# A change to a kernel

A Trainium2 kernel in raw Bass. Each change is traced through the code before it is run; then its result is given, and at the end why.

## The inputs

From the reference program:

~~~python
kernel_name = 'mk_flamingo_gated_d4_seqx_r8_c030b7'
~~~

The reference program's inputs, by name, type and shape:

~~~text
x: float32 [4, 256, 256]
ctx_512: float32 [4, 256, 64]
g_xattn: float32 [4]
g_ffn: float32 [4]
L0_xattn_W_k: float32 [64, 64]
L0_xattn_b_k: float32 [64]
L0_xattn_ln_gamma: float32 [256]
L0_xattn_ln_beta: float32 [256]
L0_ffn_gate_w: float32 [256, 8]
L0_ffn_gate_b: float32 [8]
L0_ffn_expert_w: float32 [8, 256, 256]
L0_ffn_expert_b: float32 [8, 256]
L1_xattn_Wq: float32 [256, 256]
L1_xattn_Wkv_expand: float32 [512, 64]
L1_xattn_Wout: float32 [256, 256]
L1_ffn_w_gate: float32 [1024, 256]
L1_ffn_w_up: float32 [1024, 256]
L1_ffn_w_down: float32 [256, 1024]
L2_xattn_Wq: float32 [64, 64]
L2_xattn_Wk: float32 [64, 64]
L2_xattn_gamma_raw: float32 []
L2_ffn_w12: float32 [8, 256, 256]
L2_ffn_w3: float32 [8, 256, 128]
L2_ffn_router_w: float32 [8, 256]
L2_ffn_expert_bias: float32 [8]
L2_ffn_sw1: float32 [1024, 256]
L2_ffn_sw2: float32 [1024, 256]
L2_ffn_sw3: float32 [256, 1024]
L3_ffn_W_router: float32 [8, 256]
L3_ffn_W_sgate: float32 [1, 256]
L3_ffn_Ws_gate_up: float32 [256, 1408]
L3_ffn_Ws_down: float32 [704, 256]
L3_ffn_We_gate_up: float32 [8, 256, 352]
L3_ffn_We_down: float32 [8, 176, 256]
~~~

## The kernel

This version passes the check below. Parts that the changes do not touch are left out, as marked.

~~~python
from contextlib import ExitStack
import concourse.bass as bass
from concourse import mybir
F32 = mybir.dt.float32
BF16 = mybir.dt.bfloat16
U32 = mybir.dt.uint32
ALU = mybir.AluOpType
ACT = mybir.ActivationFunctionType
X = mybir.AxisListType.X
P = 128
B, S, D, C = 4, 256, 256, 64
T = S // P
DC = D // P
W = T * D
E = 8
H_FFN = 1024
HC = H_FFN // P
# ... lines 18 to 20 left out
NH1, HD1 = 16, 16
NH3, KV3, HD3 = 32, 8, 8
G3 = NH3 // KV3
K1 = 6 * HD1
K3 = 6 * HD3
G1 = 4
M1 = G1 * (HD1 + 1)
QUAD, HALF = 32, 16
# ... lines 29 to 32 left out
BANK = 512
# ... lines 34 to 38 left out
class Signal:
    def __init__(self, sem, per=1, credit=0):
        self.sem, self.per, self.credit = sem, per, credit
    def count(self, n, k=None):
        return n * self.per + (self.per if k is None else k) + self.credit
    def free(self, n, k=0):
        return n * self.per + k + 1
class Fills:
    def __init__(self, filled, filled_before, slots, drained, drained_before, keys):
        self.filled, self.filled_before, self.slots = filled, filled_before, slots
# ... lines 49 to 53 left out
    def slot(self, i, key):
        return self.slots[self.place(i, key)]
    def drained(self, i, key):
        return self.banks_drained[self.place(i, key)]
    def empty(self, i, key):
        j, m = self.index[i, key], len(self.slots)
        return self.drained_before[j % m] + j // m
    def full(self, i, key):
        return self.filled_before + self.index[i, key] + 1
    def read(self, i, key):
        return self.empty(i, key) + 1
class Space:
    def __init__(self, tensor, at=0):
        self.tensor, self.at = tensor, at
    def take(self, n, dt=F32, parts=P):
        words = n if dt is F32 else (n + 1) // 2
        view = self.tensor[0:parts, self.at:self.at + words]
        self.at += words
        assert self.at <= self.tensor.shape[1], (self.at, self.tensor.shape)
        return view if dt is F32 else view.bitcast(dt)
def flamingo_gated(nc, x, ctx_512, g_xattn, g_ffn, W_k0, b_k0, ln_gamma, ln_beta, gate_w, gate_b, expert_w, expert_b,
                   Wq1, Wkv1, Wout1, w_gate, w_up, w_down, Wq2, Wk2, gamma_raw, w12, w3, router_w, expert_bias,
                   sw1, sw2, sw3, W_router, W_sgate, Ws_gate_up, Ws_down, We_gate_up, We_down, consts, out):
    with ExitStack() as ctx:
# ... lines 78 to 82 left out
        xs = sb("xs", [P, B, W])
# ... lines 84 to 86 left out
        ident, hadamard, iota8 = con[:, 0:P], con[:, P:2 * P], con[:, 4 * P:4 * P + E]
        conb = sb("conb", [P, 4 * P], BF16)
        identb, mask_q, mask_k, onesb = (conb[:, k * P:(k + 1) * P] for k in range(4))
        bias3 = sb("bias3", [P, E * D], BF16)
        small = Space(sb("small", [P, 1600]))
        graw, gt, gt0_half = small.take(8), small.take(8), small.take(1)
# ... lines 93 to 115 left out
        sp3 = Space(early)
# ... lines 117 to 137 left out
        def carve(*parts):
            made = []
            for s in range(2):
                sp = Space(arena[s])
                made.append([sp.take(*p) for p in parts])
            return [list(v) for v in zip(*made)]
        xn, xnT, cx, ctxT = carve((W,), (W,), (T * C,), (S, F32, C))
        base = (W + W + T * C + S,)
        _, kv0, kvT0, oT0, z0, e0 = carve(base, (T * C,), (S, F32, C), (S, F32, C), (T * S,), (T * S,))
        _, acc0, qkT, sim, work, th, aa = carve(base, (W,), (2 * S, F32, C), (T * S,), (T * S,), (T * S,), (T * S,))
        rexp = [shared[:, t * 2048:(t + 1) * 2048] for t in range(T)]
        _, qT1, kT1, nmax1, sh1, shT1, rec1 = carve(base, (NH1 * S, BF16), (NH1 * S, BF16), (T * NH1,),
# ... lines 150 to 152 left out
        ks1 = [sph.take(T * NH1 * (K1 + 2), BF16) for _ in range(2)]
        rest1 = [late[:, k * W:(k + 1) * W] for k in range(2)]
        sp1 = Space(late, 2 * W + 4 * C)
        vpad1 = [sp1.take(T * NH1 * M1) for _ in range(2)]
        xoT1 = [sp1.take(W) for _ in range(2)]
        pexp1 = [late[:, 12288 - (k + 1) * 768:12288 - k * 768] for k in range(2)]
# ... lines 159 to 171 stand in the diff
        sph = Space(shared)
        stacks3.append((sph.take(T * NH3 * 64, BF16), sph.take(T * KV3 * P, BF16)))
        stack3 = [stacks3[k] for k in (0, 0, 1, 0)]
        oT13 = [arena[s][:, base[0]:base[0] + 2 * BANK] for s in range(2)]
        _, xq, ha, hb, yqT = carve((2 * W,), (W, BF16), (T * H_FFN,), (T * H_FFN,), (T * H_FFN, BF16))
# ... lines 177 to 180 left out
        _, hsT2, hrT2 = carve(base, (HC * S,), (T * E * P,))
# ... lines 182 to 184 left out
        _, hsT3, hrT3 = carve(base, (SC3 * S,), (T * RC3 * P,))
# ... lines 186 to 195 left out
        filled = {g: sem("filled_" + g) for g in "ABC"}
        def sig(name, per=1, credit=0):
            return Signal(sem(name), per, credit)
        normed = {l: k * B for k, l in enumerate(("l0x", "l0f", "l1x", "l1f", "l2f", "l3x", "l3f"))}
        xn_ready = sig("xn_ready")
        cx_ready = {l: sig(f"{l}_cx_ready") for l in ("l0x", "l0f", "l1x")}
        l0_z_ready, l0_e_ready = sig("l0_z_ready"), sig("l0_e_ready")
        l0_pick_ready, rexp_free = sig("l0_pick_ready"), sig("rexp_free", T, 2)
        aa_ready, sim1_ready = sig("aa_ready"), sig("sim1_ready")
        q1_ready, k1_ready = ({l: sig(f"{l}_{n}") for l in ("l1x",)} for n in ("q1_ready", "k1_ready"))
        qparts_ready, kparts_ready = ({l: sig(f"{l}_{n}") for l in ("l1x", "l3x")}
                                      for n in ("qparts_ready", "kparts_ready"))
        vpad_ready = sem("vpad_ready")
# ... lines 209 to 215 stand in the diff
        lg3_ready, sc3_ready = sig("lg3_ready"), sig("sc3_ready")
        x_done = sig("x_done")
        with_credit = (rexp_free, pv_done["l1x"], pv_done["l3x"])
        counts, drains, loop_start = {g: 0 for g in "ABCV"}, [1] * 8, {}
        def plan(loop, turns, **groups):
            loop_start[loop] = list(drains)
            made = {}
            for g, (firsts, wide, keys) in groups.items():
                keys = keys if isinstance(keys, tuple) else (keys,) * turns
                keys = [(i, key) for i in range(turns) for key in keys[i]]
                made[g] = Fills(filled.get(g), counts[g], [psum[:, k * BANK:(k + wide) * BANK] for k in firsts],
                                [bank_drained[k] for k in firsts], [drains[k] for k in firsts], keys)
                counts[g] += len(keys)
                for j in range(len(keys)):
                    drains[firsts[j % len(firsts)]] += 1
            return made
        def streams(*stages):
            return [(k[0], s, *k[1:]) for stage in stages for s in range(2) for k in stage]
        pl = {}
        pl["prep0"] = plan("prep0", 1, A=([0, 1, 2], 1, [("w64",), ("xT", 0), ("xT", 1)]))
        pl["l0x"] = plan("l0x", TURNS, A=([0, 1, 2, 3, 4], 1, streams([("cT",)], [("kv",)], [("oT",)], [("sim",)], [("xT",)])))
        pl["l0f"] = plan("l0f", TURNS,
                         A=([6, 7], 1, streams([("gate",)], [("xT",)])),
                         B=([0, 1, 2, 3], 1, streams([("ex", t, k) for t in range(T) for k in range(E // 2)])),
                         C=([4, 5], 1, streams([("cT",)], [("qk",)], [("sim",)]) + [("AT", 0), ("AT", 1)]))
        pl["prep1"] = plan("prep1", 1, A=([0, 1, 2, 3], 1, [("wq",), ("wkv",), ("wout",)]))
        pl["l1x"] = plan("l1x", TURNS,
# ... lines 243 to 247 left out
                         B=([0, 2], 2, streams([("q",)], [("kv",)], [("sc", k) for k in range(NH1 // 2)])),
                         V=([6], 2, streams([("pv",)])))
        pl["prep1b"] = plan("prep1b", 1, A=([0, 1, 2, 3], 1, [("tern", w, k) for w in range(3) for k in range(2)]))
        pl["prep2a"] = plan("prep2a", 1, A=([0, 1, 2, 3], 1, [("sw", w, k) for w in range(3) for k in range(4)]))
        pl["l1f"] = plan("l1f", TURNS,
                         A=([6, 7], 1, streams([("qT",)], [("xT",)], [("yT", 0), ("yT", 1)], [("dn",)])),
                         B=([0, 1, 2, 3], 1, streams([(w, t, h) for t in range(T) for h in range(2) for w in "gu"])),
                         C=([4, 5], 1, streams([("hT", t, h) for t in range(T) for h in range(2)],
# ... lines 256 to 261 left out
        pl["l2f"] = plan("l2f", TURNS,
                         A=([6, 7], 1, (gated2(("xT", 0), ("xT", 1)), gated2())),
                         B=([0, 1, 2, 3], 1, streams([("sh", j) for j in range(HC)]
# ... lines 265 to 285 stand in the diff
            return f, wide, [(key, *place) for key, place in zip(column_keys(n), places)]
        FIRST_COLUMNS, FIRST_MAX = 10, 17
        def columns_beside(u):
            return [u - FIRST_COLUMNS] if 0 <= u - FIRST_COLUMNS < 6 else []
        def maxima_beside(u):
            n = 4 * HC - FIRST_MAX
            return range(max(0, u - FIRST_MAX) * 32 // n, max(0, u + 1 - FIRST_MAX) * 32 // n)
        pl["l3f"] = plan("l3f", TURNS,
# ... lines 294 to 296 left out
                         B=([0, 1, 2, 3], 1, streams([("sh", j) for j in range(SC3)]
                                                     + [("ro", t, k) for t in range(T) for k in range(E)])))
        def q3d(v, *dims):
            names = "abcd"[:len(dims)]
            return v.rearrange(f"p ({' '.join(names)}) -> p {' '.join(names)}", **dict(zip(names, dims)))
# ... lines 302 to 306 left out
        def _(sp):
# ... lines 308 to 338 left out
            sp.wait_ge(pl["l0f"]["B"].filled, pl["l0f"]["B"].full(TURNS - 1, ("ex", 1, T - 1, E // 2 - 1)))
            load(q3d(raw_sw[2], T, H_FFN), sw3.rearrange("(o p) i -> p o i", p=P), "sw3")
            f = pl["l1x"]["A"]
            for i in range(TURNS):
                for s in range(2):
                    sp.wait_ge(f.drained(i, ("shT", s)), f.read(i, ("shT", s)))
                    for r in range(2):
                        sp.dma_start(qT1[s][K1 + r:K1 + r + 1, :], shT1[s][r * NH1:(r + 1) * NH1, :])\
                          .then_inc(shift_in["l1x"].sem, 16)
            sp.wait_ge(pl["prep2a"]["A"].filled, pl["prep2a"]["A"].full(0, ("sw", 1, 3)))
            load(q3d(raw_w12, E * 2, D), w12.rearrange("e (h p) d -> p (e h) d", p=P), "w12")
            sp.wait_ge(pl["prep2a"]["A"].filled, pl["prep2a"]["A"].full(0, ("sw", 2, 3)))
# ... lines 351 to 354 left out
            sp.wait_ge(pl["l1f"]["A"].filled, pl["l1f"]["A"].full(TURNS - 1, ("dn", 1)))
            sp.wait_ge(pl["prep2b"]["A"].filled, pl["prep2b"]["A"].full(0, ("r",)))
            load(q3d(ws_gu, DC, 2 * H_S3), Ws_gate_up.rearrange("(c p) h -> p c h", p=P), "l3")
            load(q3d(ws_dn, SC3, D)[:, 0:SC3 - 1], Ws_down[0:(SC3 - 1) * P, :].rearrange("(j p) o -> p j o", p=P), "l3")
            load(q3d(ws_dn, SC3, D)[0:H_S3 - (SC3 - 1) * P, SC3 - 1], Ws_down[(SC3 - 1) * P:H_S3, :], "l3")
# ... lines 360 to 372 stand in the diff
                for s in range(2):
                    n = 2 * i + s
                    sp.wait_ge(x_done.sem, x_done.count(n))
                    sp.dma_start(out_v[n], q3d(xs[:, n, :], T, D)).then_inc(stored, 16)
            sp.wait_ge(stored, 16 * B)
        @block.gpsimd
        def _(pool):
# ... lines 380 to 389 left out
            pool.partition_all_reduce(wsums, wsum, P, bass.bass_isa.ReduceOp.add).then_inc(wsum_ready, 1)
# ... lines 391 to 439 left out
                pool.wait_ge(xn_ready.sem, xn_ready.count(normed["l3x"] + n))
# ... lines 441 to 448 left out
                pool.drain().then_inc(qparts_ready["l3x"].sem, 1)
# ... lines 450 to 463 left out
                pool.drain().then_inc(kparts_ready["l3x"].sem, 1)
            def value_parts(n):
# ... lines 466 to 468 left out
                pool.drain().then_inc(v_ready.sem, 1)
# ... lines 470 to 481 left out
            f, _, parts = columns_of(0)
# ... lines 483 to 486 left out
            pads(stacks3[1])
            key_parts(2)
            query_parts(2)
# ... lines 490 to 496 stand in the diff
            def banks_free(loop):
                for k in range(8):
                    pe.wait_ge(bank_drained[k], loop_start[loop][k])
            def turn(f, i, key, blocks, idn, dt=F32):
                pe.wait_ge(f.drained(i, key), f.empty(i, key))
                v = f.slot(i, key)
                v = v if dt is F32 else v.bitcast(dt)
                if blocks[0][2].shape[1] < P:
                    own_instruction(pe)
                for parts, at, src in blocks:
                    k = src.shape[0]
                    last = pe.transpose(v[0:parts, at:at + k], src, idn[0:k, 0:k])
                last.then_inc(f.filled, 1)
# ... lines 510 to 516 left out
            def next_turned(f, i):
                for s in range(2):
                    pe.wait_ge(f.drained(i, ("xT", s)), f.read(i, ("xT", s)))
# ... lines 520 to 616 left out
            def attention(layer, i, turn_columns, score_max, n_max, nshift, sh, score_exp, values, n_exp, token_blocks,
# ... lines 618 to 623 left out
                def tokens(s):
                    fv = pl[layer]["V"]
# ... lines 626 to 664 left out
                    pe.wait_ge(ready["l1x"].sem, ready["l1x"].count(2 * i + s))
# ... lines 666 to 671 left out
            def max1(i, s, k):
                pe.wait_ge(fa.drained(i, ("max", s, k)), fa.empty(i, ("max", s, k)))
                v = fa.slot(i, ("max", s, k))
                t, heads, nk = (0, range(4 * k, 4 * k + 4), P) if k < 4 else (1, range(2 * k - 8, 2 * k - 6), S)
# ... lines 676 to 691 left out
            def values1(i, s, m):
                pv, p = pl["l1x"]["V"].slot(i, ("pv", s)), pexp1[m % 2]
# ... lines 694 to 730 left out
                    pe.wait_ge(cx_ready["l1x"].sem, cx_ready["l1x"].count(2 * i + s))
# ... lines 732 to 828 left out
            def logits(f, i, s, wT, n):
                pe.wait_ge(f.drained(i, ("gate", s)), f.empty(i, ("gate", s)))
# ... lines 831 to 836 left out
            def shared_up(f, i, s, j, rows, gate_at, up_at, w_g, w_u, width):
                pe.wait_ge(f.drained(i, ("sh", s, j)), f.empty(i, ("sh", s, j)))
                v = f.slot(i, ("sh", s, j))
                for half, wT, at in ((0, w_g, gate_at), (1, w_u, up_at)):
                    for c in range(DC):
# ... lines 842 to 872 stand in the diff
                                   kT3[n][r:r + K3, j * S:(j + 1) * S], start=True, stop=True)
                mm.then_inc(f.filled, 1)
            def beside2(u):
# ... lines 876 to 882 stand in the diff
                for s in range(2):
                    logits(fa, i, s, r2T, E)
                def turn_hidden(s):
                    for t in range(T):
                        pe.wait_ge(fb.drained(i, ("ro", s, t, E // 2 - 1)), fb.read(i, ("ro", s, t, E // 2 - 1)))
# ... lines 888 to 890 left out
                for s in range(2):
# ... lines 892 to 897 left out
                    for t in range(T):
                        for k in range(E // 2):
                            if i == TURNS - 1:
                                beside2((2 * s + 1) * HC + t * E // 2 + k)
                            pe.wait_ge(fb.drained(i, ("ro", s, t, k)), fb.empty(i, ("ro", s, t, k)))
                            v = fb.slot(i, ("ro", s, t, k))
                            for c in range(DC):
                                at = c * E * 2 * H_R2 + k * BANK
                                mm = pe.matmul(v, xnT[s][:, c * S + t * P:c * S + (t + 1) * P], w12T[:, at:at + BANK],
                                               start=(c == 0), stop=(c == DC - 1))
                            mm.then_inc(fb.filled, 1)
                for s in range(2):
# ... lines 910 to 916 stand in the diff
                    v = fa.slot(i, ("dn", s))
                    pe.wait_ge(fb.drained(i, ("sh", s, HC - 1)), fb.read(i, ("sh", s, HC - 1)))
                    pe.wait_ge(fa.drained(i, ("hrT", s, 1, 0)), fa.read(i, ("hrT", s, 1, 0)))
                    pe.wait_ge(fa.drained(i, ("hrT", s, 1, 1)), fa.read(i, ("hrT", s, 1, 1)))
# ... lines 921 to 929 left out
                    if s == 0 and i < TURNS - 1:
                        turn_next("l2f", i)
# ... lines 932 to 1011 stand in the diff
            fa, fb = pl["l3f"]["A"], pl["l3f"]["B"]
            pe.wait_ge(ld["l3"], 16 * 6)
            for i in range(TURNS):
                for s in range(2):
                    logits(fa, i, s, r3T, E + 1)
                def turn_hidden(s):
                    for t in range(T):
                        pe.wait_ge(fb.drained(i, ("ro", s, t, E - 1)), fb.read(i, ("ro", s, t, E - 1)))
# ... lines 1020 to 1022 left out
                for s in range(2):
# ... lines 1024 to 1027 left out
                    for t in range(T):
                        for e in range(E):
                            pe.wait_ge(fb.drained(i, ("ro", s, t, e)), fb.empty(i, ("ro", s, t, e)))
# ... lines 1031 to 1061 left out
        def _(act):
# ... lines 1063 to 1096 left out
            for i in range(TURNS):
# ... lines 1098 to 1109 left out
                for s in range(2):
                    n = 2 * i + s
                    act.wait_ge(l0_pick_ready.sem, l0_pick_ready.count(n))
                    for t in range(T):
                        act.wait_ge(rexp_free.sem, rexp_free.free(n, t))
                        for k in range(E // 2):
                            act.wait_ge(fb.filled, fb.full(i, ("ex", s, t, k)))
                            v = fb.slot(i, ("ex", s, t, k))
                            for a in range(2):
                                e = 2 * k + a
                                last = act.activation(rexp[t][:, e * D:(e + 1) * D], v[:, a * D:(a + 1) * D], ACT.Relu,
                                                      scale=pick[s][:, t, e:e + 1])
# ... lines 1122 to 1127 left out
            def first_parts(places, src, hd, at, n):
                step = 1 if n < 3 else 2
                heads = src.rearrange("p (h k) -> p h k", k=hd)
# ... lines 1131 to 1139 left out
            for i in range(TURNS):
# ... lines 1141 to 1145 left out
                    first_parts(qv, v, HD1, 5, 1).then_inc(q1_ready["l1x"].sem, 1)
# ... lines 1147 to 1154 left out
                    last.then_inc(k1_ready["l1x"].sem, 1)
# ... lines 1156 to 1160 left out
                for s in range(2):
                    for m in range(NH1 // 2):
# ... lines 1163 to 1166 left out
                        act.wait_ge(pv_done["l1x"].sem, pv_done["l1x"].free(2 * i + s, m))
                        act.activation(q3d(pexp1[m % 2], 2, S + P), q3d(v, 2, BANK)[:, :, 0:S + P], ACT.Exp,
                                       scale=HD1 ** -0.5).then_inc(fb.drained(i, ("sc", s, m)), 1)
# ... lines 1170 to 1199 left out
            def move_columns3(n, part):
                f, wide, parts = columns_of(n)
                key, which, p = parts[part]
# ... lines 1203 to 1211 left out
            for i in range(TURNS):
# ... lines 1213 to 1221 left out
                for s in range(2):
                    for j in range(HC):
# ... lines 1224 to 1226 left out
                        act.wait_ge(fb.filled, fb.full(i, ("sh", s, j)))
                        v = fb.slot(i, ("sh", s, j))
                        act.activation(sg2[fb.place(i, ("sh", s, j))], v[:, 0:S], ACT.Silu).then_inc(sg2_ready.sem, 1)
                    if s == 1:
                        move_hidden(0)
                    for t in range(T):
                        for k in range(E // 2):
# ... lines 1234 to 1238 left out
                            act.activation(q3d(sg2[fb.place(i, ("ro", s, t, k))], 2, H_R2),
                                           q3d(v, 2, 2 * H_R2)[:, :, 0:H_R2], ACT.Silu).then_inc(sg2_ready.sem, 1)
                if i < TURNS - 1:
                    move_next(fa, i)
                move_hidden(1)
# ... lines 1244 to 1256 stand in the diff
                            move(fb, 0, key, xnT[key[1]], lambda v: v[:, 0:W])
            fa, fb = pl["l3f"]["A"], pl["l3f"]["B"]
            for i in range(TURNS):
                for s in range(2):
# ... lines 1261 to 1264 left out
                    act.activation(c4[s], c3[s], ACT.Exp, scale=-1.0).then_inc(sc3_ready.sem, 1)
# ... lines 1266 to 1270 left out
                for s in range(2):
                    for j in range(SC3):
                        act.wait_ge(fb.filled, fb.full(i, ("sh", s, j)))
# ... lines 1274 to 1287 left out
        def _(dve):
# ... lines 1289 to 1316 left out
            def norm_x(batches):
                rows = x_rows(batches)
                statistics(rows)
                one_over_root(EPS)
                for s in range(2):
                    for t in range(T):
                        last = normalised(s * T + t, xn[s][:, t * D:(t + 1) * D], rows[s * T + t])
                    last.then_inc(xn_ready.sem, 1)
# ... lines 1325 to 1479 left out
            def maxima(layer, i, s, n_max, reduce, nmax, hi, lo, shT, between=None):
                f = pl[layer]["A"]
                for k in range(n_max):
                    dst, heads = reduce(k)
# ... lines 1484 to 1497 left out
                dve.tensor_copy(shT, v[0:shT.shape[0], 0:S // 2].bitcast(BF16)).then_inc(f.drained(i, ("shT", s)), 1)
# ... lines 1499 to 1501 left out
                dve.tensor_copy(oT13[s][0:rows, :], f.slot(i, ("pv", s))[0:rows, :]).then_inc(f.drained(i, ("pv", s)), 1)
# ... lines 1503 to 1518 left out
            for i in range(TURNS):
# ... lines 1520 to 1527 left out
                    dve.wait_ge(q1_ready["l1x"].sem, q1_ready["l1x"].count(n))
# ... lines 1529 to 1533 left out
                    dve.wait_ge(k1_ready["l1x"].sem, k1_ready["l1x"].count(n))
# ... lines 1535 to 1539 left out
                        .then_inc(kparts_ready["l1x"].sem, 1)
# ... lines 1541 to 1546 left out
                for s in range(2):
                    turned_keys("l1x", i, s, 4, K1 + 2, kT1)
                    def reduce1(k):
                        nm = q3d(nmax1[s], T, NH1)
# ... lines 1551 to 1559 left out
                    sh = sh1[s].rearrange("p (t r h) -> p t r h", t=T, r=2)
# ... lines 1561 to 1603 left out
            def feed_forward1(i, last):
# ... lines 1605 to 1669 left out
                for s in range(2):
                    n = 2 * i + s
                    dve.scalar_tensor_tensor(xs[:, n, :], adj[:, n, :], keep_a, xs[:, n, :], ALU.mult, ALU.add)
                dve.drain()
            for i in range(TURNS - 1):
# ... lines 1675 to 1690 stand in the diff
                dve.drain()
                for t in range(T):
# ... lines 1693 to 1708 stand in the diff
                    dve.tensor_scalar(cw[s], lg[s], 1.0, None, ALU.add)
                    dve.drain()
                    dve.reciprocal(cw[s], cw[s])
                    dve.drain()
                    dve.tensor_tensor(lg[s], cw[s], ebias.unsqueeze(1).broadcast_to([P, T, E]), ALU.add)
# ... lines 1714 to 1727 left out
                for s in range(2):
                    n = 2 * i + s
                    for j in range(HC):
                        if i == TURNS - 1:
                            beside2(2 * s * HC + j)
                        dve.wait_ge(fb.filled, fb.full(i, ("sh", s, j)))
                        v = fb.slot(i, ("sh", s, j))
                        dve.wait_ge(sg2_ready.sem, sg2_ready.count(n, j + 1))
                        dve.tensor_tensor(hsT2[s][:, j * S:(j + 1) * S], v[:, S:2 * S], sg2[fb.place(i, ("sh", s, j))],
                                          ALU.mult).then_inc(fb.drained(i, ("sh", s, j)), 1)
                    for t in range(T):
                        if s == 1:
                            dve.wait_ge(fa.filled, fa.full(i, ("hrT", 0, t, 1)))
                        for k in range(E // 2):
# ... lines 1742 to 1745 left out
                            dve.wait_ge(sg2_ready.sem, sg2_ready.count(n, HC + t * E // 2 + k + 1))
# ... lines 1747 to 1749 left out
                                                                v[:, (2 * a + 1) * H_R2:(2 * a + 2) * H_R2], cw[s][:, t, e:e + 1],
                                                                sg[:, a * H_R2:(a + 1) * H_R2], ALU.mult, ALU.mult)
                            last.then_inc(fb.drained(i, ("ro", s, t, k)), 1)
# ... lines 1753 to 1804 stand in the diff
                    dve.wait_ge(fa.filled, fa.full(i, ("gate", s)))
                    v = fa.slot(i, ("gate", s))
                    v = q3d(v[:, 0:T * (E + 1)], T, E + 1)
# ... lines 1808 to 1810 left out
                    dve.tensor_reduce(c1[s], lg[s], X, ALU.max, negate=True).then_inc(lg3_ready.sem, 1)
# ... lines 1812 to 1863 left out
def kernel(**inputs):
# ... lines 1865 to 1879 left out
    row = _np.arange(P)
# ... lines 1881 to 1887 left out
~~~

## The check

Each version is built for the chip and then run in the instruction-level simulator with its race detector on. The run must end, and the outputs must be finite and agree with the reference within bounds. A version can fail by a data race, a semaphore race, a deadlock, NaN or inf, wrong values, a read of memory that it has not written, or a refusal by the build. The simulator fills memory that was never written with NaN and refuses most reads of bytes that still belong to an earlier tile.

## Change 1, to the kernel above

~~~diff
--- before.py
+++ after.py
@@ -159,13 +159,14 @@
         sp3 = Space(late)
         res3 = sp3.take(W)
         pexp3 = [sp3.take(2 * BANK) for _ in range(4)]
-        oT3 = [sp3.take(2 * BANK) for _ in range(2)]
+        oT3 = [sp3.take(BANK) for _ in range(2)]
+        rec3 = sp3.take(T * NH3 // 2)
         columns3 = [(adj[:].rearrange("p b k -> p (b k)"), bias3[:, :])]
         for at in (arena[0][:, base[0]:base[0] + 3072], arena[1][:, base[0]:base[0] + 3072], sp3.take(3072)):
             columns3.append((at[:, 0:2048], at[:, 2048:3072].bitcast(BF16)))
         qT3, kT3 = [q.bitcast(BF16) for q, k in columns3], [k for q, k in columns3]
-        _, _, vpad3, nmax3, sh3, shT3, rec3 = carve(base, (HC * S + T * E * P,), (T * KV3 * QUAD,), (T * NH3,),
-                                                    (T * 2 * NH3, BF16), (S, BF16, 2 * NH3), (T * NH3,))
+        _, _, vpad3, nmax3, sh3, shT3 = carve(base, (HC * S + T * E * P,), (T * KV3 * QUAD,), (T * NH3,),
+                                              (T * 2 * NH3, BF16), (2 * S, BF16, NH3))
         sph = Space(shared, 3072)
         stacks3 = [(sph.take(T * NH3 * 64, BF16), sph.take(T * KV3 * P, BF16))]
         split3 = sph.take(W)
@@ -209,7 +210,7 @@
         shift_ready = {l: sig(f"{l}_shift_ready") for l in ("l1x", "l3x")}
         shift_in = {"l1x": sig("l1x_shift_in", 32), "l3x": sig("l3x_shift_in", 64)}
         v_ready, tok_ready = sig("l3x_v_ready"), sig("l3x_tok_ready")
-        pv_done = {"l1x": sig("l1x_pv_done", NH1 // 2, 2), "l3x": sig("l3x_pv_done", KV3, 2)}
+        pv_done = {"l1x": sig("l1x_pv_done", NH1 // 2, 2), "l3x": sig("l3x_pv_done", KV3 // 2, 2)}
         xq_ready, y_ready = sig("xq_ready"), sig("y_ready", T)
         yq_ready = sig("yq_ready", T)
         sg2_ready, sg3_ready = sig("sg2_ready", HC + T * E // 2), sig("sg3_ready", SC3 + T * E)
@@ -265,21 +266,26 @@
                                                      + [("ro", t, k) for t in range(T) for k in range(E // 2)])))
         def column_keys(n):
             return [("col", n, part) for part in range(6 if n < 2 else 3)]
-        def max_keys(n):
-            return [("max", n, k) for k in range(32)] + [("shT", n)]
-        def score_keys(n):
+        UNITS = 2 * B
+        def max_keys(w):
+            return [("max", w, k) for k in range(16)]
+        def score_keys(w):
             made = []
-            for m in range(NH3 // 2):
-                made += [("sc", n, m)] + [key for at, key in inserts3[n] if at == m]
+            for m in range(8):
+                made += [("sc", w, m)] + [key for at, key in inserts3[w] if at == m]
             return made
-        inserts3 = [[(at, ("col", 2, part)) for part, at in enumerate((10, 12, 14))],
-                    [(at, ("col", 3, part)) for part, at in enumerate((4, 6, 8))], [], [(5, ("xT", 0)), (8, ("xT", 1))]]
-        pl["l3p"] = plan("l3p", 1, C=([4, 5], 1, column_keys(0) + max_keys(0) + column_keys(1)))
-        pl["l3x"] = plan("l3x", 1, A=([4, 5], 1, [key for n in range(1, B) for key in max_keys(n)]),
-                         B=([0, 2], 2, [key for n in range(B) for key in score_keys(n)]),
-                         V=([6], 2, [(name, n) for n in range(B) for name in ("pv", "tok")]))
-        def fills3(n):
-            return pl["l3p"]["C"] if n == 0 else pl["l3x"]["A"]
+        inserts3 = [[(6, ("col", 2, 0))], [(2, ("col", 2, 1)), (5, ("col", 2, 2))],
+                    [(2, ("col", 3, 0)), (5, ("col", 3, 1))], [(2, ("col", 3, 2))], [], [], [],
+                    [(4, ("xT", 0)), (6, ("xT", 1))]]
+        pl["l3p"] = plan("l3p", 1, C=([4, 5], 1, column_keys(0) + max_keys(0) + max_keys(1) + [("shT", 0), ("shT", 1)]
+                                      + column_keys(1)))
+        pl["l3x"] = plan("l3x", 1, A=([4, 5], 1, [key for w in range(2, UNITS) for key in max_keys(w) + [("shT", w)]]),
+                         B=([0, 2], 2, [key for w in range(UNITS) for key in score_keys(w)]),
+                         V=([6, 7], 1, [(name, w) for w in range(UNITS) for name in ("pv", "tok")]))
+        def fills3(w):
+            return pl["l3p"]["C"] if w < 2 else pl["l3x"]["A"]
+        def score_tile(w, k):
+            return k // 8, 4 * (w % 2) + k % 8 // 2, k % 2
         def columns_of(n):
             f, wide = (pl["l3p"]["C"], 1) if n < 2 else (pl["l3x"]["B"], 2)
             places = [(0, p) for p in range(4 // wide)] + [(1, p) for p in range(2 // wide)]
@@ -360,13 +366,14 @@
             for c in range(DC):
                 load(q3d(we_gu, DC, E, 2 * H_R3)[:, c], We_gate_up.rearrange("e (c p) h -> c p e h", p=P)[c], "l3")
             load(q3d(we_dn, RC3, D), We_down.rearrange("e i o -> (e i) o").rearrange("(j p) o -> p j o", p=P), "l3")
-            for n in range(B):
-                f = fills3(n)
-                sp.wait_ge(f.drained(0, ("shT", n)), f.read(0, ("shT", n)))
+            for w in range(UNITS):
+                f, n, b = fills3(w), w // 2, w % 2
+                sp.wait_ge(f.drained(0, ("shT", w)), f.read(0, ("shT", w)))
                 for r in range(2):
                     for par in range(2):
-                        row, src = 64 * par + K3 + r, (2 * r + par) * (NH3 // 2)
-                        sp.dma_start(qT3[n][row:row + 1, :], shT3[n % 2][src:src + NH3 // 2, :])\
+                        row, src = 64 * par + K3 + r, (2 * r + par) * (NH3 // 4)
+                        sp.dma_start(qT3[n][row:row + 1, b * 8 * S:(b + 1) * 8 * S],
+                                     shT3[n % 2][src:src + NH3 // 4, b * S:(b + 1) * S])\
                           .then_inc(shift_in["l3x"].sem, 16)
             out_v = out.rearrange("b (t p) d -> b p t d", p=P)
             for i in range(TURNS):
@@ -490,7 +497,7 @@
             key_parts(3)
             query_parts(3)
             for n in range(2, B):
-                pool.wait_ge(pv_done["l3x"].sem, pv_done["l3x"].count(n - 2))
+                pool.wait_ge(pv_done["l3x"].sem, pv_done["l3x"].count(2 * n - 3))
                 value_parts(n)
         @block.tensor
         def _(pe):
@@ -842,31 +849,38 @@
                         mm = pe.matmul(v[0:rows, half * S:(half + 1) * S], wT[:, c * width + at:c * width + at + rows],
                                        xnT[s][:, c * S:(c + 1) * S], start=(c == 0), stop=(c == DC - 1))
                 mm.then_inc(f.filled, 1)
-            def turn_columns3(n, part):
+            def turn_columns3(n, part, between=None):
                 f, wide, parts = columns_of(n)
                 key, which, p = parts[part]
                 ready = (qparts_ready, kparts_ready)[which]["l3x"]
                 pe.wait_ge(ready.sem, ready.count(n))
                 heads = (NH3 // 2, KV3)[which]
-                turn(f, 0, key, [(P, j * S + t * P, stack3[n][which][:, (t * heads + 4 * wide * p + j) * P:
-                                                                     (t * heads + 4 * wide * p + j + 1) * P])
-                                 for j in range(4 * wide) for t in range(T)], identb, BF16)
+                pe.wait_ge(f.drained(0, key), f.empty(0, key))
+                v = f.slot(0, key).bitcast(BF16)
+                for j in range(4 * wide):
+                    if j == 4:
+                        between()
+                    for t in range(T):
+                        at = (t * heads + 4 * wide * p + j) * P
+                        last = pe.transpose(v[:, j * S + t * P:j * S + (t + 1) * P], stack3[n][which][:, at:at + P], identb)
+                last.then_inc(f.filled, 1)
             def columns_turned3(n):
                 f, _, parts = columns_of(n)
                 for key, _, _ in parts[-2:]:
                     pe.wait_ge(f.drained(0, key), f.read(0, key))
-            def shift3(n):
-                f, s = fills3(n), n % 2
-                pe.wait_ge(shift_ready["l3x"].sem, shift_ready["l3x"].count(n))
-                turn(f, 0, ("shT", n), [(2 * NH3, t * P, sh3[s][:, t * 2 * NH3:(t + 1) * 2 * NH3]) for t in range(T)],
+            def shift3(w):
+                f, s, b = fills3(w), w // 2 % 2, w % 2
+                pe.wait_ge(shift_ready["l3x"].sem, shift_ready["l3x"].count(w))
+                turn(f, 0, ("shT", w), [(NH3, t * P, sh3[s][:, (T * b + t) * NH3:(T * b + t + 1) * NH3]) for t in range(T)],
                      identb, BF16)
-            def max3(n, k):
-                f = fills3(n)
-                if k == 0:
+            def max3(w, k):
+                f, n = fills3(w), w // 2
+                if w % 2 == 0 and k == 0:
                     columns_turned3(n)
-                pe.wait_ge(f.drained(0, ("max", n, k)), f.empty(0, ("max", n, k)))
-                v = f.slot(0, ("max", n, k))
-                t, j, r = k // 16, k % 16 // 2, 64 * (k % 2)
+                pe.wait_ge(f.drained(0, ("max", w, k)), f.empty(0, ("max", w, k)))
+                v = f.slot(0, ("max", w, k))
+                t, j, par = score_tile(w, k)
+                r = 64 * par
                 for a in range(2):
                     hh = 2 * j + a
                     mm = pe.matmul(v[:, a * S:(a + 1) * S], qT3[n][r:r + K3, hh * S + t * P:hh * S + (t + 1) * P],
@@ -876,7 +890,7 @@
                 for part in columns_beside(u):
                     turn_columns3(0, part)
                 for k in maxima_beside(u):
-                    max3(0, k)
+                    max3(k // 16, k % 16)
             banks_free("l2f")
             fa, fb = pl["l2f"]["A"], pl["l2f"]["B"]
             for i in range(TURNS):
@@ -910,7 +924,8 @@
                     if s == 1:
                         turn_hidden(1)
                         if i == TURNS - 1:
-                            shift3(0)
+                            for w in range(2):
+                                shift3(w)
                             for part in range(len(column_keys(1))):
                                 turn_columns3(1, part)
                     pe.wait_ge(fa.drained(i, ("dn", s)), fa.empty(i, ("dn", s)))
@@ -932,80 +947,79 @@
                 if i < TURNS - 1:
                     next_turned(fa, i)
             fb, fv = pl["l3x"]["B"], pl["l3x"]["V"]
-            def slot3(n):
-                b, l, u, jj = n // 8, n // 4 % 2, n // 2 % 2, n % 2
-                return 4 * b + 2 * jj + l, u
-            def exp3(n, m):
-                pe.wait_ge(fb.drained(0, ("sc", n, m)), fb.empty(0, ("sc", n, m)))
-                v = fb.slot(0, ("sc", n, m))
-                j, u = slot3(m)
+            def slot3(w, m):
+                l, u, jj = m // 4, m // 2 % 2, m % 2
+                return 4 * (w % 2) + 2 * jj + l, u
+            def exp3(w, m):
+                pe.wait_ge(fb.drained(0, ("sc", w, m)), fb.empty(0, ("sc", w, m)))
+                v, n = fb.slot(0, ("sc", w, m)), w // 2
+                j, u = slot3(w, m)
                 for par in range(2):
                     r = 64 * par
                     mm = pe.matmul(v[:, par * BANK:(par + 1) * BANK], kT3[n][r:r + K3 + 2, j * S + u * P:j * S + (u + 1) * P],
                                    qT3[n][r:r + K3 + 2, 2 * j * S:(2 * j + 2) * S], start=True, stop=True)
                 mm.then_inc(fb.filled, 1)
-            def values3(n, k):
-                pv = fv.slot(0, ("pv", n))
+            def values3(w, k):
+                pv = fv.slot(0, ("pv", w))
                 for par in range(2):
                     for m in (2 * k, 2 * k + 1):
-                        j, u = slot3(m)
-                        b, c = j // 4, 2 * par + m % 2
-                        mm = pe.matmul(pv[c * QUAD:(c + 1) * QUAD, b * BANK:(b + 1) * BANK],
-                                       vpad3[n % 2][:, (u * KV3 + j) * QUAD:(u * KV3 + j + 1) * QUAD],
+                        j, u = slot3(w, m)
+                        c = 2 * par + m % 2
+                        mm = pe.matmul(pv[c * QUAD:(c + 1) * QUAD, :],
+                                       vpad3[w // 2 % 2][:, (u * KV3 + j) * QUAD:(u * KV3 + j + 1) * QUAD],
                                        pexp3[m % 4][:, par * BANK:(par + 1) * BANK],
-                                       start=(k % 4 == 0), stop=(k % 4 == 3))
+                                       start=(k == 0), stop=(k == 3))
                 return mm
-            def tokens3(n):
-                pe.wait_ge(fv.drained(0, ("tok", n)), fv.empty(0, ("tok", n)))
-                v = fv.slot(0, ("tok", n))
+            def tokens3(w):
+                pe.wait_ge(fv.drained(0, ("pv", w)), fv.read(0, ("pv", w)))
+                pe.wait_ge(fv.drained(0, ("tok", w)), fv.empty(0, ("tok", w)))
+                v = fv.slot(0, ("tok", w))
                 for t in range(T):
-                    for b in range(2):
-                        for a in range(2):
-                            at = b * BANK + a * S + t * P
-                            last = pe.transpose(v[:, t * BANK + (2 * b + a) * P:t * BANK + (2 * b + a + 1) * P],
-                                                oT3[n % 2][:, at:at + P], ident)
+                    for a in range(2):
+                        last = pe.transpose(v[:, (2 * t + a) * P:(2 * t + a + 1) * P],
+                                            oT3[w % 2][:, a * S + t * P:a * S + (t + 1) * P], ident)
                 last.then_inc(tok_ready.sem, 1)
-            def exponentials3(n, maxes):
+            def exponentials3(w, maxes):
                 def some(at):
-                    for k in maxes[at * len(maxes) // 36:(at + 1) * len(maxes) // 36]:
-                        max3(n + 1, k)
-                def inserted(m):
-                    for at, key in inserts3[n]:
+                    for k in maxes[at * len(maxes) // 20:(at + 1) * len(maxes) // 20]:
+                        max3(w + 2, k)
+                def inserted(m, between):
+                    for at, key in inserts3[w]:
                         if at == m and key[0] == "col":
-                            turn_columns3(*key[1:])
+                            turn_columns3(*key[1:], between)
                         elif at == m:
                             s = key[1]
                             pe.wait_ge(xn_ready.sem, xn_ready.count(normed["l3f"] + s))
                             turn_x(fb, 0, s, key, xn[s])
-                pe.wait_ge(shift_in["l3x"].sem, shift_in["l3x"].count(n))
-                for k in range(KV3 + 1):
-                    for e in range(2):
-                        if k < KV3:
-                            exp3(n, 2 * k + e)
-                            inserted(2 * k + e)
-                        some(4 * k + e)
+                pe.wait_ge(shift_in["l3x"].sem, shift_in["l3x"].count(w))
+                for k in range(5):
+                    for h in range(2):
+                        if k < 4:
+                            exp3(w, 2 * k + h)
+                        some(4 * k + 2 * h)
+                        if k < 4:
+                            inserted(2 * k + h, lambda: some(4 * k + 2 * h + 1))
+                        if not any(at == 2 * k + h and key[0] == "col" for at, key in inserts3[w]):
+                            some(4 * k + 2 * h + 1)
                     if k == 0:
-                        pe.wait_ge(fv.drained(0, ("pv", n)), fv.empty(0, ("pv", n)))
-                        pe.wait_ge(v_ready.sem, v_ready.count(n))
+                        pe.wait_ge(fv.drained(0, ("pv", w)), fv.empty(0, ("pv", w)))
+                        pe.wait_ge(v_ready.sem, v_ready.count(w // 2))
                     else:
                         for m in (2 * k - 2, 2 * k - 1):
-                            pe.wait_ge(fb.drained(0, ("sc", n, m)), fb.read(0, ("sc", n, m)))
-                    some(4 * k + 2)
-                    if k > 0:
-                        values3(n, k - 1).then_inc(pv_done["l3x"].sem, 1)
-                    some(4 * k + 3)
+                            pe.wait_ge(fb.drained(0, ("sc", w, m)), fb.read(0, ("sc", w, m)))
+                        values3(w, k - 1).then_inc(pv_done["l3x"].sem, 1)
             banks_free("l3x")
             LEAD = 4
             for k in range(LEAD):
-                max3(1, k)
-            for n in range(B):
-                exponentials3(n, range(LEAD, 32) if n + 1 < B else [])
-                if n + 1 < B:
-                    shift3(n + 1)
-                if n + 2 < B:
+                max3(2, k)
+            for w in range(UNITS):
+                exponentials3(w, range(LEAD, 16) if w + 2 < UNITS else [])
+                if w + 2 < UNITS:
+                    shift3(w + 2)
+                if w + 3 < UNITS:
                     for k in range(LEAD):
-                        max3(n + 2, k)
-                tokens3(n)
+                        max3(w + 3, k)
+                tokens3(w)
             for s in range(2):
                 pe.wait_ge(fb.drained(0, ("xT", s)), fb.read(0, ("xT", s)))
             banks_free("l3f")
@@ -1244,13 +1258,13 @@
             for part in range(len(column_keys(1))):
                 move_columns3(1, part)
             fb = pl["l3x"]["B"]
-            for n in range(B):
-                for m in range(NH3 // 2):
-                    act.wait_ge(fb.filled, fb.full(0, ("sc", n, m)))
-                    v = fb.slot(0, ("sc", n, m))
-                    act.wait_ge(pv_done["l3x"].sem, pv_done["l3x"].free(n, m // 2))
-                    act.activation(pexp3[m % 4], v, ACT.Exp, scale=HD3 ** -0.5).then_inc(fb.drained(0, ("sc", n, m)), 1)
-                    for at, key in inserts3[n]:
+            for w in range(UNITS):
+                for m in range(8):
+                    act.wait_ge(fb.filled, fb.full(0, ("sc", w, m)))
+                    v = fb.slot(0, ("sc", w, m))
+                    act.wait_ge(pv_done["l3x"].sem, pv_done["l3x"].free(w, m // 2))
+                    act.activation(pexp3[m % 4], v, ACT.Exp, scale=HD3 ** -0.5).then_inc(fb.drained(0, ("sc", w, m)), 1)
+                    for at, key in inserts3[w]:
                         if at == m and key[0] == "col":
                             move_columns3(*key[1:])
                         elif at == m:
@@ -1675,16 +1689,17 @@
                 feed_forward1(i, False)
             feed_forward1(TURNS - 1, True)
             fa, fb = pl["l2f"]["A"], pl["l2f"]["B"]
-            def maximum3(n, k):
-                f, s = fills3(n), n % 2
-                j, par = k % 16 // 2, k % 2
-                nm = q3d(nmax3[s], T, NH3)[:, k // 16].rearrange("p (j a u) -> p j a u", a=2, u=2)[:, j, :, par]
-                dve.wait_ge(f.filled, f.full(0, ("max", n, k)))
-                dve.tensor_reduce(nm, q3d(f.slot(0, ("max", n, k)), 2, S), X, ALU.max, negate=True)\
-                   .then_inc(f.drained(0, ("max", n, k)), 1)
-            def shift_rows3(n):
-                s = n % 2
-                nm, sh = q3d(nmax3[s], T, NH3), sh3[s].rearrange("p (t r u h) -> p t r u h", t=T, r=2, u=2)
+            def maximum3(w, k):
+                f, s = fills3(w), w // 2 % 2
+                t, j, par = score_tile(w, k)
+                nm = q3d(nmax3[s], T, NH3)[:, t].rearrange("p (j a u) -> p j a u", a=2, u=2)[:, j, :, par]
+                dve.wait_ge(f.filled, f.full(0, ("max", w, k)))
+                dve.tensor_reduce(nm, q3d(f.slot(0, ("max", w, k)), 2, S), X, ALU.max, negate=True)\
+                   .then_inc(f.drained(0, ("max", w, k)), 1)
+            def shift_rows3(w):
+                s, b = w // 2 % 2, w % 2
+                nm = q3d(nmax3[s], T, NH3)[:, :, b * 16:(b + 1) * 16]
+                sh = sh3[s].rearrange("p (b t r u h) -> p b t r u h", b=2, t=T, r=2, u=2)[:, b]
                 dve.drain()
                 for t in range(T):
                     dve.tensor_copy(sh[:, t, 0], nm[:, t].rearrange("p (h u) -> p u h", u=2))
@@ -1693,16 +1708,17 @@
                     last = dve.tensor_tensor(sh[:, t, 1], nm[:, t].rearrange("p (h u) -> p u h", u=2), sh[:, t, 0],
                                              ALU.subtract)
                 last.then_inc(shift_ready["l3x"].sem, 1)
-            def shift_turned3(n):
-                f = fills3(n)
-                dve.wait_ge(f.filled, f.full(0, ("shT", n)))
-                v = f.slot(0, ("shT", n))
-                dve.tensor_copy(shT3[n % 2], v[0:2 * NH3, 0:S // 2].bitcast(BF16)).then_inc(f.drained(0, ("shT", n)), 1)
+            def shift_turned3(w):
+                f, b = fills3(w), w % 2
+                dve.wait_ge(f.filled, f.full(0, ("shT", w)))
+                v = f.slot(0, ("shT", w))
+                dve.tensor_copy(shT3[w // 2 % 2][:, b * S:(b + 1) * S], v[0:NH3, 0:S // 2].bitcast(BF16))\
+                   .then_inc(f.drained(0, ("shT", w)), 1)
             def beside2(u):
                 if u == 4:
                     norm_x(range(2))
                 for k in maxima_beside(u):
-                    maximum3(0, k)
+                    maximum3(k // 16, k % 16)
             for i in range(TURNS):
                 for s in range(2):
                     dve.wait_ge(fa.drained(i, ("gate", s)), fa.read(i, ("gate", s)))
@@ -1753,52 +1769,54 @@
                 if i < TURNS - 1:
                     norm_next(i)
                 else:
-                    shift_rows3(0)
+                    for w in range(2):
+                        shift_rows3(w)
                 for s in range(2):
                     dve.wait_ge(fa.filled, fa.full(i, ("dn", s)))
                     n, v = 2 * i + s, fa.slot(i, ("dn", s))
                     dve.scalar_tensor_tensor(xs[:, n, :], v, gt[:, 6:7], xs[:, n, :], ALU.mult, ALU.add)\
                        .then_inc(fa.drained(i, ("dn", s)), 1)
                     if i == TURNS - 1 and s == 0:
-                        shift_turned3(0)
-                dve.drain()
-            def sums3(n):
+                        for w in range(2):
+                            shift_turned3(w)
+                dve.drain()
+            def sums3(w):
                 f = pl["l3x"]["V"]
-                dve.wait_ge(pv_done["l3x"].sem, pv_done["l3x"].count(n))
-                dve.tensor_copy(oT3[n % 2], f.slot(0, ("pv", n))).then_inc(f.drained(0, ("pv", n)), 1)
-            def results3(n):
-                f, s = pl["l3x"]["V"], n % 2
-                dve.wait_ge(tok_ready.sem, tok_ready.count(n))
+                dve.wait_ge(pv_done["l3x"].sem, pv_done["l3x"].count(w))
+                dve.tensor_copy(oT3[w % 2], f.slot(0, ("pv", w))).then_inc(f.drained(0, ("pv", w)), 1)
+            def results3(w):
+                f, n, b = pl["l3x"]["V"], w // 2, w % 2
+                v = f.slot(0, ("tok", w)).rearrange("p (t g n k) -> p t n g k", t=T, g=G3, k=HALF)
+                r = rec3.rearrange("p (t n g) -> p t n g", t=T, g=G3)
+                o = q3d(res3, T, D)[:, :, b * P:(b + 1) * P]
+                dve.wait_ge(tok_ready.sem, tok_ready.count(w))
                 for t in range(T):
-                    v = f.slot(0, ("tok", n))[:, t * BANK:(t + 1) * BANK].rearrange("p (b g n k) -> p b n g k", b=2, g=G3, k=HALF)
-                    r = rec3[s][:, t * NH3:(t + 1) * NH3].rearrange("p (b n g) -> p b n g", b=2, g=G3)
-                    o = res3[:, t * D:(t + 1) * D].rearrange("p (b n g k) -> p b n g k", b=2, g=G3, k=HD3)
-                    dve.reciprocal(r, v[:, :, :, :, HD3])
-                    dve.drain()
-                    for b in range(2):
-                        last = dve.tensor_tensor(o[:, b], v[:, b, :, :, 0:HD3],
-                                                 r[:, b].unsqueeze(3).broadcast_to([P, KV3 // 2, G3, HD3]), ALU.mult)
-                last.then_inc(f.drained(0, ("tok", n)), 1)
-                dve.drain()
-                dve.scalar_tensor_tensor(xs[:, n, :], res3, gt[:, 3:4], xs[:, n, :], ALU.mult, ALU.add)
+                    dve.reciprocal(r[:, t], v[:, t, :, :, HD3])
+                dve.drain()
+                for t in range(T):
+                    last = dve.tensor_tensor(o[:, t].rearrange("p (n g k) -> p n g k", g=G3, k=HD3), v[:, t, :, :, 0:HD3],
+                                             r[:, t].unsqueeze(3).broadcast_to([P, KV3 // 2, G3, HD3]), ALU.mult)
+                last.then_inc(f.drained(0, ("tok", w)), 1)
+                dve.drain()
+                x = q3d(xs[:, n, :], T, D)[:, :, b * P:(b + 1) * P]
+                dve.scalar_tensor_tensor(x, o, gt[:, 3:4], x, ALU.mult, ALU.add)
                 dve.drain()
             dve.wait_ge(qparts_ready["l3x"].sem, qparts_ready["l3x"].count(1))
             norm_x(range(2, 4))
-            for n in range(1, B):
-                for k in range(32):
-                    maximum3(n, k)
-                    if k == 3 and n >= 2:
-                        results3(n - 2)
-                if n == 3:
-                    dve.wait_ge(qparts_ready["l3x"].sem, qparts_ready["l3x"].count(3))
-                    norm_x(range(2))
-                shift_rows3(n)
-                sums3(n - 1)
-                shift_turned3(n)
-            for n in range(B - 2, B):
-                if n == B - 1:
-                    sums3(n)
-                results3(n)
+            for w in range(2, UNITS):
+                for k in range(16):
+                    maximum3(w, k)
+                    if k == 3 and w >= 3:
+                        results3(w - 3)
+                shift_rows3(w)
+                sums3(w - 2)
+                shift_turned3(w)
+            results3(UNITS - 3)
+            dve.wait_ge(qparts_ready["l3x"].sem, qparts_ready["l3x"].count(3))
+            norm_x(range(2))
+            for w in range(UNITS - 2, UNITS):
+                sums3(w)
+                results3(w)
             fa, fb = pl["l3f"]["A"], pl["l3f"]["B"]
             for i in range(TURNS):
                 for s in range(2):
~~~

### Trace

1. Hunks in order.
- Layout: `oT3` shrinks to one bank each, `rec3` moves to `late`, and `shT3` becomes 32 partitions by 2*S bf16.
- `pv_done["l3x"]` has per 4.
- Plans go to 8 units `w`; V becomes banks 6 and 7, one wide; `inserts3` is spread over units.
- SP: four half-row DMAs per unit on `shift_in["l3x"]`.
- Pool: wait on `count(2 * n - 3)`.
- PE: `turn_columns3` takes `between`; `shift3`, `max3`, `exp3`, `values3`, `tokens3`, `exponentials3` and the lead loop work by unit.
- ACT: loops by unit.
- DVE: `maximum3`, `shift_rows3`, `shift_turned3`, `sums3`, `results3` and the final order change.

2. Space in `late`. The new total is 512 + 4*1024 + 2*512 + 32 + 3072 = 8736 words, against 9728 before. The arenas lose `rec3` (64 words), while each `shT3` grows from 128 to 256 words, for a net of +64 per arena. That growth is small, and the arena's limit is not printed.

3. Do the maxima and shift indices agree? Unit 5 has n=2, b=1. `score_tile(5, 11)` gives t=1, j=4+1=5, par=1. `nm` addresses heads 4j+2a+1. `shift_rows3` takes heads 16..31 and writes `sh[:, t, r]`, and `sh3` splits as 2*2*2*2*8 = 128 columns. `shift3` turns columns (2b+t)*32 for 32, giving rows r*16+par*8+h. SP reads from (2r+par)*8 for 8 rows and 256 columns, and writes 2048 elements at b*2048. The indices agree.

4. Values and results. Unit w, m=0..7: `slot3` gives l=m//4, u=m//2%2, j=4b+2jj+l. Each of the four quadrants of bank 6 gets k=0..3, with start at k=0 only, which clears just that quadrant's bits. After the turn, column (2t+a)*128 + par*64 + (2jj+l)*16 + k equals t*256+g*64+n*16+k, as `"p (t g n k)"` reads it. The output goes to b*128+(n g k). `rec3` holds 2*4*4 = 32. The DVE operands keep one PSUM input each.

5. `pexp3` reuse. ACT for unit w, pair k waits `free` = 4w+k+1; less credit 2 this means 4w+k-1 finished pairs, so pair k-2 is done and that pair's two slots are free. `sums3(w)` waits 4w+6, all four pairs. Pool n=2 waits `count(1)` = 10, so both units of batch 0 are read. This closes.

6. Can V or A lock up? PE in unit 0 issues max 2 k=4..15, `shift3(2)`, max 3 k=0..3, `tokens3(0)`. DVE does maxima 2, `shift_rows3(2)`, `sums3(0)`, `shift_turned3(2)`, maxima 3 k=0..3, `results3(0)`. Max (3,1) has index 18 and needs index 16, shT 2, drained; DVE reaches that because `pv_done` for unit 0 came earlier. Last trips: `tokens3(5)` needs `sums3(5)`, in DVE's w=7 trip after shift rows 7. Unit 7's `xT` needs `norm_x(range(2))`, placed before `sums3(6)`; `tokens3(6)` follows on PE. No cycle appears.

7. Are all maxima issued? `some` runs with at=0..19 over 12 keys, and a column insert calls at=4k+2h+1 through `between` at j=4 instead. In `l3p` wide is 1, j stops at 3, so `between` None is never called. `columns_turned3(2)` is reached at `max3(4,0)`, after unit 1, where ("col",2,2) was inserted at m=5; batch 3's last part is in unit 3, before `max3(6,0)`. Nothing is missed.

8. `shT3` reuse: `shift_turned3(w+4)` follows PE `shift3(w+4)`, issued after PE waited `shift_in.count(w+2)` = 64(w+3), the total of all DMAs up to w+2. The half is free if that total is unambiguous.

9. Is `shift_in` unambiguous? PE waits `shift_in["l3x"].count(w)` = 64(w+1). SP waits only `f.drained(0, ("shT", w))` and then issues four DMAs of +16. Before, `shT` n+1 could be turned only after `exponentials3(n)`, whose first line waits 64(n+1); one batch's DMAs were in flight at that wait. Now PE runs `shift3(0)` and `shift3(1)` in the last l2f turn, and DVE drains both back to back in `shift_turned3`. SP issues units 0 and 1, eight DMAs totalling 128, with no wait on the first four. PE's wait for 64 in unit 0 comes later.

10. Does anything order these eight? The only SP waits are on the PSUM drain counters. The Trainium skill's DMA page says completion is not FIFO per issuing engine and that two in-flight DMAs sharing a semaphore can satisfy the earlier wait before its data has landed. The value 64 may therefore include increments of unit 1 while a row of unit 0 is still being written. `exp3` reads those rows of `qT3[0]`.

11. Does it recur? `shift3(2)` is issued after `exponentials3(0)` and before unit 1's wait for 128, so unit 2's DMAs can be in flight beside unit 1's. The same holds at unit 6's wait for 448, with unit 7's four DMAs issued after `shift3(7)` in unit 5. Only unit 7's wait for 512 is the full total.

12. The indices, banks and queue orders hold as traced. The fault is structural: waits of 64, 128 and so on that increments of a later unit can meet. It is met first at unit 0, and a data race on `qT3` rows would be its consequence, so the semaphore race ranks first. The forecast is that the race detector objects to `shift_in["l3x"]`.

Verdict before the run: it fails with a semaphore race (chance of passing: 17 in 100).

### Result

The version failed with a semaphore race.

~~~text
SemaphoreRace: PE (I-3579) waits for semaphore $152 l3x_shift_in >= 64, which can be met by SP (I-113) (incremented it to 16), SP (I-114) (incremented it to 32), SP (I-115) (incremented it to 48), SP (I-116) (incremented it to 64) and also by SP (I-118) (incremented it to 80), SP (I-119) (incremented it to 96), SP (I-120) (incremented it to 112), SP (I-121) (incremented it to 128): on hardware the wait may pass after either.
~~~

## Trying a fix

Steps 9 to 11 found it. PE I-3579 is unit 0's wait on l3x_shift_in for 64; SP I-113 to I-116 are unit 0's four row DMAs, I-118 to I-121 unit 1's. Adjacent units need separate semaphores, with SP and PE counting each by w // 2; units of one parity are ordered.

~~~diff
--- before.py
+++ after.py
@@ -209,5 +209,5 @@
         vpad_ready = sem("vpad_ready")
         shift_ready = {l: sig(f"{l}_shift_ready") for l in ("l1x", "l3x")}
-        shift_in = {"l1x": sig("l1x_shift_in", 32), "l3x": sig("l3x_shift_in", 64)}
+        shift_in = {"l1x": sig("l1x_shift_in", 32), "l3x": [sig(f"l3x_shift_in{k}", 64) for k in range(2)]}
         v_ready, tok_ready = sig("l3x_v_ready"), sig("l3x_tok_ready")
         pv_done = {"l1x": sig("l1x_pv_done", NH1 // 2, 2), "l3x": sig("l3x_pv_done", KV3 // 2, 2)}
@@ -375,5 +375,5 @@
                         sp.dma_start(qT3[n][row:row + 1, b * 8 * S:(b + 1) * 8 * S],
                                      shT3[n % 2][src:src + NH3 // 4, b * S:(b + 1) * S])\
-                          .then_inc(shift_in["l3x"].sem, 16)
+                          .then_inc(shift_in["l3x"][b].sem, 16)
             out_v = out.rearrange("b (t p) d -> b p t d", p=P)
             for i in range(TURNS):
@@ -992,5 +992,6 @@
                             pe.wait_ge(xn_ready.sem, xn_ready.count(normed["l3f"] + s))
                             turn_x(fb, 0, s, key, xn[s])
-                pe.wait_ge(shift_in["l3x"].sem, shift_in["l3x"].count(w))
+                arrived = shift_in["l3x"][w % 2]
+                pe.wait_ge(arrived.sem, arrived.count(w // 2))
                 for k in range(5):
                     for h in range(2):
~~~

Each semaphore receives 64 per unit of its parity, four units in all. Unit w+2's DMAs follow PE's wait for unit w through shift3(w+2), DVE's drain and SP's wait, so no uncounted increment can meet that wait. The same chain protects shT3 before unit w+4. One more semaphore is used. The remaining risks are a left-out use of shift_in["l3x"] and a fault in the rest of the large change that the race hid. Chance of passing: 84 in 100.

The patched version passed the check.

The run confirms that no semaphore or data race is left for the detector and that the outputs agree; it does not test a chip, on which the patched version was not run. The patch cures the fault: each wait now counts increments that unit w+1 cannot supply. It adds no wait, gives up no overlap and no part of the change, and costs one semaphore. The risk named for left-out uses of `shift_in["l3x"]` did not show.

## Why change 1 failed

The rule comes from the message and from the Trainium skill's DMA page: with two DMAs in flight on one semaphore, a wait can pass before the first has landed. In the original kernel `shift3(n + 1)` was issued after the wait for batch n, and that order kept one counter safe. A chip could let `exp3` read stale rows of `qT3[0]` (not run).

The trace in hindsight. The forecast was right. Step 9 decided it, with eight DMAs before PE's first wait, and step 10 added that nothing orders them. The message confirms both. Step 8 made its closure depend on an unambiguous total, and step 9 settled that against the failing version; per-parity semaphores restore it. Step 11's later waits, for 128 and for 448, are not named by the message, which stops at the first wait. Step 2 left the arena limit open and step 5 took the credit of 2 on trust, since its increments are left out; the patched version, with the same layout and `pv_done`, settles both for the simulator.

To carry over. When a change issues DMAs further ahead, check for each shared DMA semaphore whether every increment that a wait does not count is still ordered after that wait, or after all the increments that the wait counts. Either order is enough; an increment ordered after neither races.
